# A change to a kernel

A Trainium2 kernel in raw Bass. Each change is traced through the code before it is run; then its result is given, and at the end why.

## The inputs

From the reference program:

~~~python
kernel_name = 'mk_macaron_d1_jaxref_r8_eb19ef'
_drawn_inputs = setup_inputs
def setup_inputs(seed: int=0):
    np.random.seed(seed)
    _w = jnp.asarray
    def _L0_attn_setup():
        import jax, jax.numpy as jnp
        import numpy as np
        B, T, C, H = (4, 256, 128, 16)
        D = C // H
        SCALE = float(np.sqrt(C / H))
        key = jax.random.key(seed)
        ks = jax.random.split(key, 6)
        s = 0.02
        return {'X': jax.random.normal(ks[0], (B, T, C), dtype=jnp.float32), 'Wq': jax.random.normal(ks[1], (C, C), dtype=jnp.float32) * s, 'Wk': jax.random.normal(ks[2], (C, C), dtype=jnp.float32) * s, 'Wv': jax.random.normal(ks[3], (C, C), dtype=jnp.float32) * s, 'Wo': jax.random.normal(ks[4], (C, C), dtype=jnp.float32) * s, 'bo': jax.random.normal(ks[5], (C,), dtype=jnp.float32) * s}
    _L0_attn_in = _L0_attn_setup()
    def _L0_ffn_setup():
        import jax, jax.numpy as jnp
        import numpy as np
        BLOCK = 16
        _GRID = jnp.array([0.0, 0.5, 1.0, 1.5, 2.0, 3.0, 4.0, 6.0], dtype=jnp.float32)
        _MID = jnp.array([0.25, 0.75, 1.25, 1.75, 2.5, 3.5, 5.0], dtype=jnp.float32)
        def fp4_quant_dequant(x):
            shape = x.shape
            xb = x.reshape(shape[:-1] + (shape[-1] // BLOCK, BLOCK))
            scale = jnp.max(jnp.abs(xb), axis=-1, keepdims=True) / 6.0
            scale = jnp.maximum(scale, jnp.float32(1e-12))
            xn = xb / scale
            idx = jnp.searchsorted(_MID, jnp.abs(xn))
            q = _GRID[idx] * jnp.sign(xn) * scale
            return q.reshape(shape)
        def fp4_linear(x, w):
            xq = fp4_quant_dequant(x)
            wq = fp4_quant_dequant(w)
            return jnp.einsum('bsk,nk->bsn', xq, wq)
        key = jax.random.key(seed)
        k1, k2, k3, k4 = jax.random.split(key, 4)
        H, I = (128, 352)
        x = jax.random.normal(k1, (4, 512, H), dtype=jnp.float32)
        w_gate = jax.random.normal(k2, (I, H), dtype=jnp.float32) * 0.02
        w_up = jax.random.normal(k3, (I, H), dtype=jnp.float32) * 0.02
        w_down = jax.random.normal(k4, (H, I), dtype=jnp.float32) * 0.02
        return {'x': x, 'w_gate': w_gate, 'w_up': w_up, 'w_down': w_down}
    _L0_ffn_in = _L0_ffn_setup()
    _d = {'L0_attn_X': _L0_attn_in['X'], 'L0_attn_Wq': _L0_attn_in['Wq'], 'L0_attn_Wk': _L0_attn_in['Wk'], 'L0_attn_Wv': _L0_attn_in['Wv'], 'L0_attn_Wo': _L0_attn_in['Wo'], 'L0_attn_bo': _L0_attn_in['bo'], 'L0_ffn_w_gate': _L0_ffn_in['w_gate'], 'L0_ffn_w_up': _L0_ffn_in['w_up'], 'L0_ffn_w_down': _L0_ffn_in['w_down']}
    _x0 = _d['L0_attn_X']
    _d['L0_attn_X'] = jax.random.normal(jax.random.fold_in(jax.random.key(seed), 1), (16, 256, 128), dtype=_x0.dtype)
    del _x0
    return _d
def setup_inputs(seed=0):
    import zlib
    import numpy as np
    out = dict(_drawn_inputs(seed))
    spreads = {}
    factors = {'L0_attn_Wq': 8.0,
     'L0_attn_Wk': 8.0,
     'L0_attn_Wv': 7.223,
     'L0_attn_Wo': 7.073,
     'L0_ffn_w_gate': 5.66,
     'L0_ffn_w_up': 5.501,
     'L0_ffn_w_down': 5.522}
    for name, (base, spread) in spreads.items():
        noise = np.random.default_rng([zlib.crc32(name.encode()), seed]).standard_normal(out[name].shape)
        drawn = base * np.exp(spread * noise) if base else spread * noise
        out[name] = jnp.asarray(drawn.astype(out[name].dtype))
    for name, factor in factors.items():
        out[name] = (out[name] * factor).astype(out[name].dtype)
    return out
~~~

## The kernel

This version passes the check below. Parts that the changes do not touch are left out, as marked.

~~~python
from contextlib import ExitStack
import numpy as np
import concourse.bass as bass
from concourse import mybir
F32 = mybir.dt.float32
BF16 = mybir.dt.bfloat16
I16 = mybir.dt.int16
ALU = mybir.AluOpType
ACT = mybir.ActivationFunctionType
AX_X = mybir.AxisListType.X
P = 128
T = 256
NT = T // P
H = 16
D = 8
BLOCK = 16
# ... lines 17 to 22 stand in the diff
SROWS = QROWS + NM_PARTS
MASK_RUN = 5
MASK_ROWS = -(-T // MASK_RUN)
MASK_POWER = 25
ROWS = SROWS + MASK_ROWS
VW = 32
SLOT = VW // 2
# ... lines 30 to 46 left out
)) for step in steps.split()}
# ... lines 48 to 54 left out
ALONE = FFN_LAG["hq"] - FFN_LAG["xq"]
LAST_ORDER = "hT0 dn0 hT1 dn1".split()
HALF_STEPS = 9
ATT_LAG = {step: lag for lag, steps in enumerate((
    "lnS lnA lnE",
# ... lines 60 to 74 stand in the diff
OT_TURNS = 2
XT_TURNS = 2
NM_TURNS = ATT_UNROLL - 1
NM_BUFFERS = 2
FFN1_END = 13
WEIGHTS_BUSY = 13
X_BUSY = ({2: 10, 11: 6, 12: 6, 13: 3, 14: 3, 15: 3}, {1: 14, 2: 8, 3: 6})
NM_BUSY = {0: 8, 1: 5}
FFN_TURN = " ".join(f"f.{step}" for step in FFN_ORDER)
WARM = """
f.hT0 f.xT lnN f.hT1 f.xq f.gu0 xT xTc f.lnV f.gu1 qk c1 third f.hq f.h0 f.h1 lnS lnA split lnE f.xr f.lnS f.dn0 f.hr f.lnN f.dn1 v c2 stack
"""
FIRST_SCORES = """
third f.hT0 f.xT lnN f.hT1 f.xq f.gu0 xT xTc f.gu1 qk c1 f.dn0 f.dn1 f.hq f.h0 f.h1 split f.hr f.xr v c2 stack
# ... lines 89 to 100 stand in the diff
"""
SECOND_GATES = "f.xT f.xq f.gu0 oT0 f.gu1 f.hq n0 f.xr f.h0 f.h1 f.hr f.lnN f.xa"
THIRD_GATES = "f.hs f.xT f.xq f.gu0 oT1 f.gu1 f.hq n1"
THIRD_PRODUCTS = "f.xr f.h0 f.h1 f.hr f.lnN f.xa yT"
FOURTH_GATES = "f.hs f.hT0 f.xT f.hT1 f.xq f.gu0 yTc f.gu1 wo f.dn0 f.hq wa"
FOURTH_PRODUCTS = "f.xr f.h0 sS f.h1 sA sE f.lnN f.xa f.hr f.dn1"
ATT_TO_FFN = [(0, 16, FULL.replace("ST4", "f.lnN f.xa ST4")), (1, 17, FULL.replace("ST4", "f.lnN f.xa ST4")), (None, 18, FULL), (None, 19, FULL),
              (1, 20, LAST_PROBS), (2, 20, LAST_RESIDUAL), (2, 21, LAST_VALUES), (3, 22, SECOND_GATES),
              (4, 22, THIRD_GATES), (None, 21, "sS sA sE"), (4, 22, THIRD_PRODUCTS), (5, 22, FOURTH_GATES), (5, 22, FOURTH_PRODUCTS)]
VECTOR_COPIES = {"oc0": (14, 15), "oc1": (14,), "yTc": (13, 14), "f.xT": (0,)}
WOVEN_THIRDS = 3
BEHIND_EXPS = 12
# ... lines 113 to 123 stand in the diff
SERIES.update({f"AV{g}": ("AV", g, GROUPS) for g in range(GROUPS)})
def count(step, b):
    name, n, length = SERIES[step]
    return name, length * b + n + 1
def bank_user_before(step, it, batches):
    at = ATT_ORDER.index(step)
    users = [s for s in ATT_ORDER if ATT_BANK.get(s) == ATT_BANK[step]]
    earlier = [s for s in users if ATT_ORDER.index(s) < at][::-1]
    later = [s for s in users if ATT_ORDER.index(s) >= at][::-1]
    if not isinstance(it, int):
        s, back = (earlier[0], 0) if earlier else (later[0], 1)
        return s, it - back - ATT_LAG[s]
    for back in range(it + 1):
        for s in (earlier if back == 0 else users[::-1]):
            if 0 <= it - back - ATT_LAG[s] < batches:
                return s, it - back - ATT_LAG[s]
    return None
def first(b, n):
    return isinstance(b, int) and b < n
def in_tail(c, b):
    return isinstance(b, int) and (b, c) in TAIL
def scores_taken_before(bank, b, c):
    k = TAIL.index((b, c))
    earlier = [n for n in range(k) if TAIL_BANKS[n] == bank]
    if earlier:
# ... lines 149 to 157 left out
    return isinstance(b, int) and b in VECTOR_COPIES[step]
def wait_apart(eng, semaphore, n, passed):
    eng.wait_ge(semaphore, n)
    if not isinstance(n, int):
        eng.sem_inc(passed, 1)
class Pipeline:
    def __init__(self, order, lag, unroll, batches, steps, end=None):
        self.order, self.lag, self.unroll, self.batches, self.steps = order, lag, unroll, batches, steps
# ... lines 166 to 177 left out
        for it in its:
# ... lines 179 to 183 left out
def all_phases(eng, ffn1, att, ffn2, last, done=0):
# ... lines 185 to 204 left out
        for it in {turn[n] for turn in turns} - {None}:
            for step, lag in pipeline.lag.items():
                assert (pipeline is ffn, it, step) in woven or not 0 <= it - lag < pipeline.batches, (it, step)
def macaron_kernel(nc, X, Wq, Wk, Wv, Wo, bo, Wg, Wu, Wd, out):
    NB, _, C = X.shape
# ... lines 210 to 220 left out
    with ctx:
        def sb(name, shape, dt=F32, home=ctx):
            return home.enter_context(nc.sbuf_tensor(name, shape, dt))
        def sem(name):
            return ctx.enter_context(nc.semaphore(name))
        x_all = sb("x_all", [P, NB, NT, C])
        ident = sb("ident", [P, P])
        ident_bf = sb("ident_bf", [P, P], BF16)
# ... lines 229 to 251 left out
        class NormBuffers:
            def __init__(self, n, turns, kept=1):
# ... lines 254 to 263 left out
                self.shift_ready = sem(f"{n}_shift_ready")
                self.out_ready = sem(f"{n}_out_ready")
# ... lines 266 to 282 left out
        aln = NormBuffers("aln", 1)
        gln = NormBuffers("gln", 0, NB)
        a_xT = sb("a_xT", [P, XT_TURNS, T])
        qk_rest = sb("qk_rest", [P, 2 * T])
        qk_parts = sb("qk_parts", [P, PART_TURNS, PARTS, 2 * T], BF16)
# ... lines 288 to 300 stand in the diff
        q_dram = nc.dram_tensor("q_parts", (ATT_UNROLL, PARTS, D, H, T), BF16, kind="Internal").ap()
        k_dram = nc.dram_tensor("k_parts", (ATT_UNROLL, 2 * PARTS - 1, D, H, T), BF16, kind="Internal").ap()
        banks = [ctx.enter_context(nc.psum_tensor(f"bank{i}", [P, 512], F32)) for i in range(8)]
        s0, s1, s2, st0, st1, ot0, at0, at1 = banks
        att_ps = {"s0": s0, "s1": s1, "s2": s2, "st0": st0, "st1": st1, "ot0": ot0, "at0": at0, "at1": at1}
# ... lines 306 to 315 left out
        x_loaded = [sem(f"x_loaded{i}") for i in range(len(X_CHUNKS))]
        w_cleared, w_loaded, wd_loaded, wa_loaded, bias_loaded = (
            sem("w_cleared"), sem("w_loaded"), sem("wd_loaded"), sem("wa_loaded"), sem("bias_loaded"))
        v_cleared = sem("v_cleared")
        wqk_ready, consts, ones_ready, ones_stacked = sem("wqk_ready"), sem("consts"), sem("ones_ready"), sem("ones_stacked")
        mask_q_ready, mask_k_ready, masks_stacked = sem("mask_q_ready"), sem("mask_k_ready"), sem("masks_stacked")
        wT_filled, wT_read = sem("wT_filled"), sem("wT_read")
        h_half_ready, x_amax_ready = sem("h_half_ready"), sem("x_amax_ready")
        f_sum_ready, f_squares_ready, f_var_ready = sem("f_sum_ready"), sem("f_squares_ready"), sem("f_var_ready")
        f_xT_filled, f_xT_read = sem("f_xT_filled"), sem("f_xT_read")
        gu_filled = [sem(f"gu{j}_filled") for j in range(NT)]
        silu_ready = [sem(f"gu{j}_silu_ready") for j in range(NT)]
        h_ready = [sem(f"gu{j}_h_ready") for j in range(NT)]
        hT_filled = [sem(f"hT{j}_filled") for j in range(NT)]
        hT_read = [sem(f"hT{j}_read") for j in range(NT)]
        dn_filled, x_ready = sem("dn_filled"), sem("x_ready")
        series = sorted({name for name, _, _ in SERIES.values()})
        filled = {k: sem(f"{k}_filled") for k in series}
        taken = {k: sem(f"{k}_taken") for k in series}
# ... lines 335 to 341 stand in the diff
        last_dn = (st1, ot0)
        def halved(base, b):
            return base and isinstance(b, int) and b == LAST
        def alone(b):
            return isinstance(b, int) and b + ALONE >= NB
        passed_act = sem("passed_act")
        passed_sp, passed_pool, passed_dve, passed_pe = sem("passed_sp"), sem("passed_pool"), sem("passed_dve"), sem("passed_pe")
        CONSTS = 8
        block = ctx.enter_context(nc.Block())
        @block.sync
        def _(sp):
            def load_x(n):
                lo, hi = X_CHUNKS[n]
                sp.dma_start(x_all[:, lo:hi], x_dram[:, lo:hi]).then_inc(x_loaded[n], 16)
            load_x(0)
            raw = w_raw[:, :].rearrange("p (t c) -> p t c", c=P)
            for n, w in ((0, Wg), (KT, Wu)):
                sp.dma_start(raw[:, n:n + KT - 1, :], w[0:(KT - 1) * P, :].rearrange("(t p) c -> p t c", p=P)).then_inc(w_loaded, 16)
                sp.dma_start(raw[0:KLAST, n + KT - 1, :], w[(KT - 1) * P:I, :]).then_inc(w_loaded, 16)
            load_x(1)
            sp.dma_start(w_raw[:, wn_gu:wn_gu + I], Wd).then_inc(wd_loaded, 16)
            load_x(2)
            for n, w in enumerate((Wq, Wk, Wv, Wo)):
                sp.dma_start(wqkvo[:, n, :], w).then_inc(wa_loaded, 16)
# ... lines 366 to 371 left out
            sp.wait_ge(ones_ready, 1)
            sp.dma_start(k_stack[QROWS:SROWS, :, :, :].rearrange("p s h t -> p (s h) t"),
                         ones[:, :].unsqueeze(1).to_broadcast([NM_PARTS, ATT_UNROLL * H, T])).then_inc(ones_stacked, 16)
            for stack, rows, ready, steps in ((q_stack, mask_q, mask_q_ready, MASK_RUN + 1), (k_stack, mask_k, mask_k_ready, MASK_RUN + 2)):
                sp.wait_ge(ready, steps)
                sp.dma_start(stack[SROWS:ROWS, :, :, :].rearrange("p s h t -> p (s h) t"),
                             rows[:, :].unsqueeze(1).to_broadcast([MASK_ROWS, ATT_UNROLL * H, T])).then_inc(masks_stacked, 16)
            def stack(b, s, it):
                wait_apart(sp, parts3_ready, b + 1, passed_sp)
                if not first(b, 1):
                    wait_apart(sp, stacks_loaded, 16 * N_LOADED * b, passed_sp)
# ... lines 383 to 385 left out
                wait_apart(sp, parts_stored, 16 * N_STORED * (b + 1), passed_sp)
                if not first(b, ATT_UNROLL):
                    wait_apart(sp, filled["ST"], CHUNKS * (b - ATT_UNROLL + 1), passed_sp)
                part = D * H * T
                for stack, parts, apart in ((q_stack, q_dram[s], 0), (k_stack, k_dram[s], part)):
                    turns = bass.AP(parts.tensor, parts.offset, [[H * T, PARTS * D], [apart, PARTS], [1, H * T]])
                    sp.dma_start(stack[0:QROWS, s], turns).then_inc(stacks_loaded, 16)
                width = HG * P
# ... lines 394 to 405 stand in the diff
            with sp.Fori(0, LAST, 1) as b:
                wait_apart(sp, x_ready, b + NB + 1, passed_sp)
                sp.dma_start(out_dram[:, b, :, :], x_all[:, b, :, :]).then_inc(stored, 16)
            for j in range(NT):
                sp.wait_ge(last_x, j + 1)
                sp.dma_start(out_dram[:, LAST, j, :], x_all[:, LAST, j, :]).then_inc(stored, 16)
            sp.wait_ge(stored, 16 * (LAST + NT))
        @block.gpsimd
        def _(pool):
# ... lines 415 to 418 left out
            nc.gpsimd.memset(ident_bf[:, :], 0.0).then_inc(consts, 1)
# ... lines 420 to 425 left out
            def inverse_std(ln, n):
                pool.wait_ge(ln.step, LNSTEPS * (n + 1))
                nc.gpsimd.tensor_tensor(ln.mean_neg[:, :], ln.mv[:, :, 0], minus_one[:, :], ALU.mult).then_inc(ln.mean_neg_ready, 1)
                at = n
                if ln.kept == 1:
                    at = 0
# ... lines 432 to 500 left out
            def bias(b, s, it):
                pool.wait_ge(aln.out_ready, NT * (b + 1))
                nc.gpsimd.tensor_tensor(x_all[:, b, :, :], x_all[:, b, :, :], bias2[:, :, :], ALU.add).then_inc(bias_added, 1)
            def mask(c):
                r = c % 3
                heads, stride = (2, T) if r < 2 else (HG, P)
                def f(b, s, it):
                    wait_apart(pool, taken["ST"], CHUNKS * b + c + 1, passed_pool)
                    v = probs[:, c, :].rearrange("p (h q) -> p h q", q=stride)[:, :, 0:P]
                    nc.gpsimd.affine_select(out=v, in_=v, compare_op=ALU.is_ge, fill=0.0, base=0,
                                            pattern=[[0, heads], [1, P]], channel_multiplier=-1).then_inc(masked, 1)
# ... lines 512 to 540 left out
        def _(act):
            def norm_apply(ln, by, turn, n, b, out_used):
# ... lines 543 to 545 left out
                at = 0 if by.kept == 1 else b
# ... lines 547 to 591 left out
                    def f(b, s, it):
                        act.wait_ge(gu_filled[j], b + base + 1)
                        if base or not first(b, 1):
                            act.wait_ge(h_ready[j], b + base)
                        nc.scalar.activation(f_silu[:, j, :], ps.gate[j][:, 0:I], ACT.Silu).then_inc(silu_ready[j], 1)
                    return f
                def h_copy(j):
                    def f(b, s, it):
                        act.wait_ge(hT_filled[j], b + base + 1)
                        if base or not first(b, 1):
                            act.wait_ge(dn_filled, b + base)
                        cols = slice(P * j, P * j + P)
                        nc.scalar.copy(f_hT[:, 0:KT - 1, cols],
                                       ps.hT[:, 0:(KT - 1) * P].rearrange("p (t c) -> p t c", c=P)).then_inc(hT_read[j], 1)
                        nc.scalar.copy(f_hT[0:KLAST, KT - 1, cols], ps.hT[0:KLAST, (KT - 1) * P:KT * P]).then_inc(hT_read[j], 1)
# ... lines 607 to 614 left out
            def wait_filled(step, b):
                k, n = count(step, b)
                act.wait_ge(filled[k], n)
                return att_ps[ATT_BANK[step]], taken[k]
            def a_norm(b, s, it):
                norm_apply(aln, aln, 0, b, b, (filled["xT"], b) if not first(b, 1) else None)
            def a_x_copy(b, s, it):
                ps, done = wait_filled("xT", b)
                if not first(b, XT_TURNS):
                    act.wait_ge(filled["v"], b - XT_TURNS + 1)
                nc.scalar.copy(a_xT[:, s % XT_TURNS, :], ps[:, 0:T]).then_inc(done, 1)
            def first_parts(b, s, it):
                ps, _ = wait_filled("qk", b)
                if not first(b, PART_TURNS):
                    act.wait_ge(parts_stored, 16 * N_STORED * (b - PART_TURNS + 1))
                nc.scalar.copy(qk_parts[:, s % PART_TURNS, 0, :], ps[:, :]).then_inc(parts1_ready, 1)
            def second_parts(b, s, it):
                act.wait_ge(taken["qk"], b + 1)
                nc.scalar.copy(qk_parts[:, s % PART_TURNS, 1, :], qk_rest[:, :]).then_inc(parts2_ready, 1)
            def v_copy(b, s, it):
                ps, done = wait_filled("v", b)
                if first(b, 1):
                    act.wait_ge(consts, CONSTS)
                if not first(b, ATT_UNROLL):
# ... lines 639 to 649 stand in the diff
                    ps, done = wait_filled(f"ST{c}", b)
                    if in_tail(c, b):
                        ps = att_ps[TAIL_BANKS[TAIL.index((b, c))]]
                    if not first(b, 1):
                        act.wait_ge(filled["AV"], GROUPS * (b - 1) + g + 1)
                    nc.scalar.activation(probs[:, c, :], ps[:, :], ACT.Exp, scale=SCALE).then_inc(done, 1)
                return f
            def o_copy(pair):
                def f(b, s, it):
                    if copied_by_vector(f"oc{pair}", b):
                        return
                    act.wait_ge(filled["AV"], GROUPS * b + 2 * pair + 2)
                    if not first(b, OT_TURNS):
                        act.wait_ge(filled["oT"], NT * (b - OT_TURNS + 1))
                    nc.scalar.copy(oT[:, s % OT_TURNS, pair, :], att_ps[AV_BANK][:, 0:T]).then_inc(taken["AV"], 1)
                return f
            def y_copy(b, s, it):
                if copied_by_vector("yTc", b):
                    return
                ps, done = wait_filled("yT", b)
                if not first(b, 1):
                    act.wait_ge(filled["wo"], b)
                nc.scalar.copy(yT[:, :], ps[:, 0:T]).then_inc(done, 1)
# ... lines 673 to 675 left out
            ffn1.peeled([0, 1, 2])
            act.wait_ge(wT_filled, 1)
            for n in range(2):
                nc.scalar.copy(wguT[:, n, :], banks[n][:, 0:I]).then_inc(wT_read, 1)
            ffn1.peeled([3, 4])
# ... lines 681 to 687 stand in the diff
                def f():
                    act.wait_ge(last_filled, j + 1)
                    nc.scalar.copy(x_all[:, LAST, j, :], last_dn[j][:, 0:C]).then_inc(last_x, 1)
                return f
            last = {f"hT{j}": lambda j=j: ffn2.steps[f"hT{j}"](LAST, LAST % FFN_UNROLL, ffn2.stop - 1) for j in range(NT)}
# ... lines 693 to 695 left out
        def _(dve):
# ... lines 697 to 699 left out
            def quantise(*jobs, x_with_amax=None):
# ... lines 701 to 704 left out
                for q, s, n, src, released, ready in jobs:
                    if q is not x_with_amax:
                        for source in ready:
                            dve.wait_ge(*source)
                        nc.vector.tensor_reduce(q.amax[:, :], blocks(q, src), AX_X, ALU.max, apply_absolute_value=True).then_inc(q.step, 1)
# ... lines 710 to 726 left out
                for q, s, n, src, released, ready in jobs:
                    wait(q, n, 4)
                    upper = q.normed[:, :].bitcast(I16).rearrange("p (n two) -> p n two", two=2)[:, :, 1]
# ... lines 730 to 754 left out
            def norm_variance(ln, n):
                dve.wait_ge(ln.step, LNSTEPS * n + 2 * NT)
                nc.vector.tensor_scalar(ln.var_eps[:, :], ln.mv[:, :, 1], EPS, None, ALU.add).then_inc(ln.step, 1)
# ... lines 758 to 771 left out
            def quantise_half(j, s):
# ... lines 773 to 789 left out
                upper = q.normed[:, cols].bitcast(I16).rearrange("p (n two) -> p n two", two=2)[:, :, 1]
# ... lines 791 to 840 left out
                    def f(b, s, it):
                        n = b + base
                        dve.wait_ge(silu_ready[j], n + 1)
                        if base or not first(b, 1):
                            dve.wait_ge(hquant.step, QSTEPS * (n - 1) + NORMED)
                        nc.vector.tensor_tensor(f_h[:, j, :], f_silu[:, j, :], ps.up[j][:, 0:I], ALU.mult).then_inc(h_ready[j], 1)
# ... lines 847 to 863 left out
            def wait_filled(step, b):
                k, n = count(step, b)
                dve.wait_ge(filled[k], n)
                return att_ps[ATT_BANK[step]], taken[k]
# ... lines 868 to 870 left out
            def rest(b, s, it):
                dve.wait_ge(parts1_ready, b + 1)
                if not first(b, 1):
                    dve.wait_ge(parts3_ready, b)
                nc.vector.tensor_tensor(qk_rest[:, :], att_ps[ATT_BANK["qk"]][:, :], qk_parts[:, s % PART_TURNS, 0, :],
                                        ALU.subtract).then_inc(taken["qk"], 1)
            def row_max(c):
# ... lines 878 to 892 stand in the diff
                    v = ps[:, 0:H * SLOT].rearrange("p (h w) -> p h w", w=SLOT)
                    if not first(b, 1):
                        dve.wait_ge(filled["yT"], b)
                    nc.vector.reciprocal(row_inv[:, j, :], v[:, :, D]).then_inc(inv_ready, 1)
                    dve.wait_ge(inv_ready, NT * b + j + 1)
                    nc.vector.tensor_tensor(y[:, j, :].rearrange("p (h d) -> p h d", d=D), v[:, :, 0:D],
                                            row_inv[:, j, :].unsqueeze(2).to_broadcast([P, H, D]), ALU.mult).then_inc(done, 1)
                return f
            def wo_add(b, s, it):
                ps, done = wait_filled("wo", b)
# ... lines 903 to 905 left out
            def o_copy(pair):
                def f(b, s, it):
                    if copied_by_vector(f"oc{pair}", b):
                        dve.wait_ge(filled["AV"], GROUPS * b + 2 * pair + 2)
                        dve.wait_ge(filled["oT"], NT * (b - OT_TURNS + 1))
                        nc.vector.tensor_copy(oT[:, s % OT_TURNS, pair, :], att_ps[AV_BANK][:, 0:T]).then_inc(taken["AV"], 1)
                return f
            def y_copy(b, s, it):
                if copied_by_vector("yTc", b):
                    ps, done = wait_filled("yT", b)
                    dve.wait_ge(filled["wo"], b)
                    nc.vector.tensor_copy(yT[:, :], ps[:, 0:T]).then_inc(done, 1)
            def out_stats(b, s, it):
                wait_apart(dve, taken["wo"], b + 1, passed_dve)
                norm_stats(gln, b, b)
# ... lines 921 to 927 stand in the diff
            all_phases(dve, ffn1, Pipeline(ATT_ORDER, ATT_LAG, ATT_UNROLL, NB, steps), ffn2, {})
        @block.tensor
        def _(pe):
            def keep_busy(bank, times):
                for _ in range(times):
                    nc.tensor.matmul(bank[:, :], zeros_bf[:, 0, :], zeros_bf[:, :, :].rearrange("p h k -> p (h k)"), start=True, stop=True)
# ... lines 934 to 949 left out
                    last = nc.tensor.transpose(banks[7][0:rows, C * t:C * t + C], wd[:, t, 0:rows], ident[:, :])
                last.then_inc(wT_filled, 1)
            def ffn(base, ps):
                def x_transpose(b, s, it):
# ... lines 954 to 960 stand in the diff
                    if isinstance(b, int):
                        keep_busy(ps.xT, X_BUSY[n // NB].get(b, 0))
                    pe.wait_ge(xquant.ready, n + 1)
                    for j in range(NT):
                        last = nc.tensor.transpose(ps.xT[:, P * j:P * j + P], xquant.out[:, s, C * j:C * j + C], ident[:, :])
                    last.then_inc(f_xT_filled, 1)
                def gate_up(j):
                    def f(b, s, it):
                        n = b + base
                        if base and first(b, 1):
                            for bank in (("s0", "s1"), ("s2",))[j]:
                                pe.wait_ge(taken["ST"], last_scores_in(bank))
                        pe.wait_ge(f_xT_read, n + 1)
                        if base or not first(b, 1):
                            pe.wait_ge(h_ready[j], n)
                        x = f_xT[:, s, P * j:P * j + P]
                        nc.tensor.matmul(ps.gate[j][:, 0:I], x, wguT[:, 0, :], start=True, stop=True)
                        nc.tensor.matmul(ps.up[j][:, 0:I], x, wguT[:, 1, :], start=True, stop=True).then_inc(gu_filled[j], 1)
                    return f
                def h_transpose(j):
                    def f(b, s, it):
                        n = b + base
                        if base and first(b, 1):
                            pe.wait_ge(taken["ST"], CHUNKS * NB)
                        if halved(base, b):
                            pe.wait_ge(last_ready, j + 1)
                        elif base and j == 0:
                            pe.wait_ge(h_half_ready, b + 1)
                        else:
                            pe.wait_ge(hquant.ready, n + 1)
                        if j:
                            pe.wait_ge(hT_read[0], 2 * (n + 1))
                        elif base or not first(b, 1):
                            pe.wait_ge(hT_read[1], 2 * n)
                        for t in range(KT):
                            k = P if t < KT - 1 else KLAST
                            last = nc.tensor.transpose(ps.hT[0:k, P * t:P * t + P],
                                                       hquant.out[:, s, I * j + P * t:I * j + P * t + k], ident[:, :])
                        last.then_inc(hT_filled[j], 1)
# ... lines 1000 to 1007 left out
                    def f():
                        pe.wait_ge(x_ready, 2 * NB - 1)
                        down_half(last_dn[j][:, 0:C], LAST, 2 * NB - 1, j).then_inc(last_filled, 1)
                    return f
                def down(j):
                    def f(b, s, it):
                        n = b + base
                        if j == 0:
                            if not base and first(b, 1):
                                pe.wait_ge(wT_read, 4)
                            if base or not first(b, 1):
                                pe.wait_ge(x_ready, n)
                            if base and first(b, 1):
                                pe.wait_ge(taken["ST"], CHUNKS * NB)
                        last = down_half(ps.dn[:, C * j:C * j + C], b, n, j)
                        if j == NT - 1:
                            last.then_inc(dn_filled, 1)
# ... lines 1025 to 1031 left out
            def bank_for(step, b, it):
                user = bank_user_before(step, it, NB)
                if user:
                    k, n = count(*user)
                    pe.wait_ge(taken[k], n)
                elif ATT_BANK[step] == "st1":
                    pe.wait_ge(f_xT_read, NB)
                elif ATT_BANK[step] in ("s0", "s1", "s2", "st0"):
                    for ready in h_ready:
                        pe.wait_ge(ready, NB)
                elif ATT_BANK[step] == "at0":
                    pe.wait_ge(x_ready, NB)
                return att_ps[ATT_BANK[step]], filled[SERIES[step][0]]
            def a_x_transpose(b, s, it):
                ps, done = bank_for("xT", b, it)
                pe.wait_ge(aln.out_ready, NT * (b + 1))
# ... lines 1048 to 1050 left out
            def qk(b, s, it):
# ... lines 1052 to 1054 left out
                pe.wait_ge(taken["xT"], b + 1)
                for n in range(2):
                    last = nc.tensor.matmul(ps[:, T * n:T * n + T], wqk[:, n].rearrange("c d h -> c (d h)"), a_xT[:, s % XT_TURNS, :], start=True, stop=True)
                last.then_inc(done, 1)
            def v(b, s, it):
                ps, done = bank_for("v", b, it)
                pe.wait_ge(taken["xT"], b + 1)
                for j in range(NT):
# ... lines 1063 to 1069 stand in the diff
                    if c == 0 and first(b, 1):
                        pe.wait_ge(ones_stacked, 16)
                        pe.wait_ge(masks_stacked, 16 * 2)
                    if c == 0:
                        pe.wait_ge(stacks_loaded, 16 * N_LOADED * (b + 1))
                    for h in range(n):
                        last = nc.tensor.matmul(ps[:, keys * h:keys * h + keys], q_stack[0:ROWS, s, h0 + h, P * j:P * j + P],
# ... lines 1077 to 1091 stand in the diff
                    if in_tail(c, b):
                        bank = TAIL_BANKS[TAIL.index((b, c))]
                        name, n = scores_taken_before(bank, b, c)
                        pe.wait_ge(taken[name], n)
# ... lines 1096 to 1103 stand in the diff
                        last = nc.tensor.matmul(ps[:, w * n:w * n + w], k_stack[0:SROWS, s, HG * g + h, k0:k0 + P],
                                                q_stack[0:SROWS, s, HG * g + h, q0:T], start=True, stop=True)
                    last.then_inc(done, 1)
                return f
            def attend(g):
                pair, half = g // 2, g % 2
                def window(s, j, i):
                    head = 2 * HG * pair + 2 * i + half
                    at = VW * head + (0 if half else SLOT)
                    return v_stack[:, s, j, at:at + VW]
                def f(b, s, it):
                    ps = att_ps[AV_BANK]
                    if half == 0:
                        if g == 0 and first(b, 1):
                            pe.wait_ge(x_ready, NB)
                        else:
                            pe.wait_ge(taken["AV"], PAIRS * b + pair)
                    if g == 0:
                        pe.wait_ge(taken["v"], b + 1)
                    pe.wait_ge(masked, CHUNKS * b + 3 * g + 3)
# ... lines 1124 to 1132 left out
                    last.then_inc(filled["AV"], 1)
                return f
            def o_transpose(j):
                def f(b, s, it):
                    ps, done = bank_for(f"oT{j}", b, it)
                    pe.wait_ge(taken["AV"], PAIRS * (b + 1))
                    for g in range(PAIRS):
                        last = nc.tensor.transpose(ps[:, P * g:P * g + P], oT[:, s % OT_TURNS, g, P * j:P * j + P], ident[:, :])
                    last.then_inc(done, 1)
                return f
            def y_transpose(b, s, it):
                ps, done = bank_for("yT", b, it)
                pe.wait_ge(taken["oT"], NT * (b + 1))
                for j in range(NT):
                    last = nc.tensor.transpose(ps[:, P * j:P * j + P], y[:, j, :], ident[:, :])
                last.then_inc(done, 1)
            def wo(b, s, it):
                ps, done = bank_for("wo", b, it)
                pe.wait_ge(taken["yT"], b + 1)
# ... lines 1152 to 1158 stand in the diff
            steps.update({f"oT{j}": o_transpose(j) for j in range(NT)})
            (ffn1, _), (ffn2, last) = ffn(0, ffn1_ps), ffn(NB, ffn2_ps)
            ffn1.peeled(range(5))
            transpose_down()
            all_phases(pe, ffn1, Pipeline(ATT_ORDER, ATT_LAG, ATT_UNROLL, NB, steps), ffn2, last, 5)
# ... lines 1164 to 1181 left out
~~~

## The check

Each version is built for the chip and then run in the instruction-level simulator with its race detector on. The run must end, and the outputs must be finite and agree with the reference within bounds. A version can fail by a data race, a semaphore race, a deadlock, NaN or inf, wrong values, a read of memory that it has not written, or a refusal by the build. The simulator fills memory that was never written with NaN and refuses most reads of bytes that still belong to an earlier tile.

## Change 1, to the kernel above

~~~diff
--- before.py
+++ after.py
@@ -17,6 +17,9 @@
 HG = 4
 GROUPS = H // HG
 CHUNKS = 3 * GROUPS
+HALVES = 2
+HH = H // HALVES
+S_BLOCKS = [block for g in range(GROUPS) for block in ((0, HG * g, HG), (1, HG * g, 2), (1, HG * g + 2, 2))]
 PARTS = 3
 QROWS = PARTS * PARTS * D
 NM_PARTS = 2
@@ -60,15 +63,15 @@
     "lnN bias xT xTc qk c1 split c2",
     "third stack v",
     "",
-    "S0 S1 S2 S3 S4 S5 S6 S7 S8 S9 S10 S11",
-    "nmS nm ST0 ST1 ST2 ST3 ST4",
+    "S0 S1 S2 S3 S4 S5 S6 S7 S8 S9 S10 S11 ns0 nm0",
+    "ns1 nm1 ST0 ST1 ST2 ST3 ST4",
     "ST5 ST6 ST7 ST8 ST9 ST10 ST11 AV0 AV1 AV2 AV3 oc0 oc1",
     "oT0 oT1 n0 n1 yT yTc wo wa sS sA sE",
 )) for step in steps.split()}
 ATT_ORDER = """
-nmS ST5 S0 oT0 third  ST6 n0 S1  ST7 nm lnN S2 stack  ST8 S3 oT1 n1 AV0 AV1 bias
-ST9 oc0 xT S4  ST10 xTc lnS S5 yT  yTc ST11 lnA S6  ST0 lnE S7 wo qk c1
-ST1 wa S8  ST2 split S9 AV2 AV3  ST3 c2 oc1 sS S10 v  ST4 sA S11 sE
+ns1 ST5 S0 oT0 third  ST6 n0 S1  ST7 nm1 lnN S2 stack  ST8 S3 oT1 n1 AV0 AV1 bias
+ST9 oc0 xT S4  ST10 xTc lnS S5 yT  yTc ns0 ST11 lnA S6  ST0 lnE S7 wo qk c1
+ST1 wa S8  ST2 split S9 nm0 AV2 AV3  ST3 c2 oc1 sS S10 v  ST4 sA S11 sE
 """.split()
 ATT_UNROLL = 4
 PART_TURNS = 2
@@ -89,12 +92,12 @@
 """
 FIRST_REST = "f.hT0 f.hT1 f.dn0 f.dn1 f.hq f.hr"
 REST_TRANSPOSES = "f.hT0 f.hT1 f.dn0 f.dn1"
-REST_SCORES = "S0 S1 S2 lnS S3 f.hT0 S4 lnA S5 f.hT1 S6 lnE S7 f.dn0 S8 f.dn1 S9 S10 S11"
+REST_SCORES = "S0 S1 S2 lnS S3 f.hT0 S4 lnA S5 f.hT1 S6 lnE S7 f.dn0 S8 ns0 f.dn1 S9 S10 nm0 S11"
 FULL = " ".join(ATT_ORDER)
 FFN_TO_ATT = [(13, None, FFN_TURN), (14, 0, WARM), (15, 1, WARM), (16, 2, WARM), (17, 3, WARM), (18, 4, FIRST_SCORES),
               (19, None, FIRST_REST), (20, None, REST_TRANSPOSES), (21, 4, REST_SCORES), (None, 1, "bias"), (None, 2, "bias"),
               (None, 3, "bias"), (None, 4, "bias"), (None, 5, FULL), (None, 6, FULL), (None, 7, FULL)]
-LAST_PROBS = "nmS ST5 oT0 n0  ST6 nm f.xq  ST7 oT1  ST8  ST9 n1  ST10  ST11 AV0 yT f.xr"
+LAST_PROBS = "ns1 ST5 oT0 n0  ST6 nm1 f.xq  ST7 oT1  ST8  ST9 n1  ST10  ST11 AV0 yT f.xr"
 LAST_RESIDUAL = "f.lnN f.xa  ST0  ST1 AV1 oc0 yTc  ST2 AV2  ST3  ST4 AV3 wo f.xq oc1 wa sS sA sE"
 LAST_VALUES = """
 ST5  ST6 f.xT  ST7 oT0 n0  ST8  ST9 AV0  ST10  ST11 f.xr f.gu0 AV1 f.gu1 oT1 n1 oc0 yT yTc AV2 AV3 f.h0 wo f.h1 wa oc1
@@ -113,11 +116,12 @@
 TAIL = [(14, c) for c in range(5, CHUNKS)] + [(15, c) for c in range(CHUNKS)]
 TAIL_BANKS = "st1 st0 s0 s1 s2 st1 st0 s0 s1 s2 st1 st0 s2 st1 st0 s2 st1 st0 st1".split()
 assert sorted(FFN_ORDER) == sorted(FFN_LAG) and sorted(FFN2_ORDER) == sorted(FFN2_LAG) and sorted(ATT_ORDER) == sorted(ATT_LAG)
-ATT_BANK = {"oT0": "at0", "oT1": "at0", "yT": "at0", "wo": "at0", "nm": "at1", "xT": "at1", "qk": "at1", "v": "at1"}
+ATT_BANK = {"oT0": "at0", "oT1": "at0", "yT": "at0", "wo": "at0", "nm0": "at1", "nm1": "at1", "xT": "at1", "qk": "at1", "v": "at1"}
 ATT_BANK.update({f"S{c}": f"s{c % 3}" for c in range(CHUNKS)})
 ATT_BANK.update({f"ST{c}": f"st{c % 2}" for c in range(CHUNKS)})
 AV_BANK = "ot0"
-SERIES = {k: (k, 0, 1) for k in ("xT", "qk", "v", "nm", "yT", "wo")}
+SERIES = {k: (k, 0, 1) for k in ("xT", "qk", "v", "yT", "wo")}
+SERIES.update({f"nm{n}": ("nm", n, HALVES) for n in range(HALVES)})
 SERIES.update({f"oT{j}": ("oT", j, NT) for j in range(NT)})
 SERIES.update({f"S{c}": ("S", c, CHUNKS) for c in range(CHUNKS)})
 SERIES.update({f"ST{c}": ("ST", c, CHUNKS) for c in range(CHUNKS)})
@@ -288,13 +292,13 @@
         q_stack = sb("q_stack", [P, ATT_UNROLL, H, T], BF16)
         k_stack = sb("k_stack", [P, ATT_UNROLL, H, T], BF16)
         v_stack = sb("v_stack", [P, ATT_UNROLL, NT, H * VW])
-        nm = sb("nm", [P, NM_BUFFERS, NT, NM_PARTS * H])
-        nmT = sb("nmT", [NM_PARTS * H, ATT_UNROLL, T], BF16)
+        nm = sb("nm", [P, NM_BUFFERS, HALVES, NT, NM_PARTS * HH])
+        nmT = sb("nmT", [NM_PARTS * HH, HALVES, ATT_UNROLL, T], BF16)
         row_inv = sb("row_inv", [P, NT, H])
         y = sb("y", [P, NT, C])
         yT = sb("yT", [P, T])
-        def nm_upper(s, j):
-            return nm[:, s % NM_BUFFERS, j].bitcast(BF16).rearrange("p (w two) -> p w two", two=2)[:, :, 1]
+        def nm_upper(s, half):
+            return nm[:, s % NM_BUFFERS, half].bitcast(BF16).rearrange("p j (w two) -> p j w two", two=2)[:, :, :, 1]
         def v_slots(s, n):
             return v_stack[:, s:s + n].rearrange("p s j (h w) -> p (s j) h w", w=VW)[:, :, :, SLOT:VW]
         v_stack_words = v_stack[:, :, :, :].rearrange("p s j w -> p (s j w)").bitcast(BF16).rearrange("p (n w) -> p n w", w=HG * P)
@@ -335,7 +339,8 @@
         parts1_ready, parts2_ready, parts3_ready = (
             sem("parts1_ready"), sem("parts2_ready"), sem("parts3_ready"))
         parts_stored, stacks_loaded, bias_added = sem("parts_stored"), sem("stacks_loaded"), sem("bias_added")
-        nm_step, nm_loaded, masked, inv_ready = sem("nm_step"), sem("nm_loaded"), sem("masked"), sem("inv_ready")
+        nm_step, masked, inv_ready = sem("nm_step"), sem("masked"), sem("inv_ready")
+        nm_loaded = [sem(f"nm{n}_loaded") for n in range(HALVES)]
         stored = sem("stored")
         last_step, last_ready, last_filled, last_x = sem("last_step"), sem("last_ready"), sem("last_filled"), sem("last_x")
         LAST = NB - 1
@@ -394,12 +399,17 @@
                 sp.dma_start(q_stack[QROWS:SROWS, s].rearrange("p h t -> p (h t)").rearrange("p (n w) -> p n w", w=width),
                              zeros_bf[0:NM_PARTS].rearrange("p h k -> p (h k)").unsqueeze(1)
                              .to_broadcast([NM_PARTS, H * T // width, width])).then_inc(stacks_loaded, 16)
-            def load_nm(b, s, it):
-                wait_apart(sp, taken["nm"], b + 1, passed_sp)
-                if not first(b, NM_TURNS):
-                    wait_apart(sp, filled["ST"], CHUNKS * (b - NM_TURNS + 1), passed_sp)
-                sp.dma_start(q_stack[QROWS:SROWS, s, :, :], nmT[:, s, :]).then_inc(nm_loaded, 16)
-            att = Pipeline(ATT_ORDER, ATT_LAG, ATT_UNROLL, NB, {"stack": stack, "nm": load_nm})
+            def load_nm(half):
+                heads = slice(HH * half, HH * half + HH)
+                def f(b, s, it):
+                    wait_apart(sp, taken["nm"], HALVES * b + half + 1, passed_sp)
+                    if not first(b, 1):
+                        wait_apart(sp, nm_loaded[half], 16 * b, passed_sp)
+                    sp.dma_start(q_stack[QROWS:SROWS, s, heads, :], nmT[:, half, s, :]).then_inc(nm_loaded[half], 16)
+                return f
+            sp_steps = {"stack": stack}
+            sp_steps.update({f"nm{n}": load_nm(n) for n in range(HALVES)})
+            att = Pipeline(ATT_ORDER, ATT_LAG, ATT_UNROLL, NB, sp_steps)
             att.peeled(range(att.start))
             att.loop(sp)
             att.peeled(range(att.end, att.stop))
@@ -639,11 +649,13 @@
                     act.wait_ge(filled["AV"], GROUPS * (b - ATT_UNROLL + 1))
                 nc.scalar.copy(v_slots(s, 1)[:, :, :, 0:D],
                                ps[:, 0:T].rearrange("p (j h d) -> p j h d", j=NT, d=D)).then_inc(done, 1)
-            def nm_copy(b, s, it):
-                ps, done = wait_filled("nm", b)
-                if not first(b, NM_TURNS):
-                    act.wait_ge(nm_loaded, 16 * (b - NM_TURNS + 1))
-                nc.scalar.copy(nmT[:, s, :], ps[0:NM_PARTS * H, 0:P].bitcast(BF16)).then_inc(done, 1)
+            def nm_copy(half):
+                def f(b, s, it):
+                    ps, done = wait_filled(f"nm{half}", b)
+                    if not first(b, NM_TURNS):
+                        act.wait_ge(nm_loaded[half], 16 * (b - NM_TURNS + 1))
+                    nc.scalar.copy(nmT[:, half, s, :], ps[0:NM_PARTS * HH, 0:P].bitcast(BF16)).then_inc(done, 1)
+                return f
             def exp(c):
                 g = c // 3
                 def f(b, s, it):
@@ -681,7 +693,8 @@
             act.wait_ge(wT_filled, 2)
             nc.scalar.mul(wdT[:, 0:KT - 1, :], banks[7][:, 0:(KT - 1) * C].rearrange("p (t c) -> p t c", c=C), 0.5).then_inc(wT_read, 1)
             nc.scalar.mul(wdT[0:KLAST, KT - 1, :], banks[7][0:KLAST, (KT - 1) * C:KT * C], 0.5).then_inc(wT_read, 1)
-            steps = {"lnN": a_norm, "xTc": a_x_copy, "c1": first_parts, "c2": second_parts, "v": v_copy, "nm": nm_copy, "yTc": y_copy}
+            steps = {"lnN": a_norm, "xTc": a_x_copy, "c1": first_parts, "c2": second_parts, "v": v_copy, "yTc": y_copy}
+            steps.update({f"nm{n}": nm_copy(n) for n in range(HALVES)})
             steps.update({f"ST{c}": exp(c) for c in range(CHUNKS)})
             steps.update({f"oc{pair}": o_copy(pair) for pair in range(PAIRS)})
             def last_copy(j):
@@ -878,15 +891,18 @@
                 def f(b, s, it):
                     ps, done = wait_filled(f"S{c}", b)
                     if c == 0 and not first(b, NM_BUFFERS):
-                        dve.wait_ge(filled["nm"], b - NM_BUFFERS + 1)
-                    j, h0, n = (0, 4 * c, 4) if c < 4 else (1, 2 * (c - 4), 2)
-                    nc.vector.tensor_reduce(nm[:, s % NM_BUFFERS, j, h0:h0 + n], ps[:, :].rearrange("p (h k) -> p h k", h=n), AX_X,
+                        dve.wait_ge(filled["nm"], HALVES * (b - NM_BUFFERS + 1))
+                    j, h0, n = S_BLOCKS[c]
+                    half, at = h0 // HH, h0 % HH
+                    nc.vector.tensor_reduce(nm[:, s % NM_BUFFERS, half, j, at:at + n], ps[:, :].rearrange("p (h k) -> p h k", h=n), AX_X,
                                             ALU.max, negate=True).then_inc(done, 1)
                 return f
-            def split_max(b, s, it):
-                dve.wait_ge(taken["S"], CHUNKS * (b + 1))
-                upper = nm[:, s % NM_BUFFERS].bitcast(BF16).rearrange("p j (w two) -> p j w two", two=2)[:, :, :, 1]
-                nc.vector.tensor_tensor(upper[:, :, H:], nm[:, s % NM_BUFFERS, :, 0:H], upper[:, :, 0:H], ALU.subtract).then_inc(nm_step, 1)
+            def split_max(half):
+                def f(b, s, it):
+                    dve.wait_ge(taken["S"], CHUNKS * b + CHUNKS // HALVES * (half + 1))
+                    upper = nm_upper(s, half)
+                    nc.vector.tensor_tensor(upper[:, :, HH:], nm[:, s % NM_BUFFERS, half, :, 0:HH], upper[:, :, 0:HH], ALU.subtract).then_inc(nm_step, 1)
+                return f
             def normalise(j):
                 def f(b, s, it):
                     ps, done = wait_filled(f"oT{j}", b)
@@ -921,7 +937,7 @@
             ffn1, ffn2 = ffn(0, ffn1_ps), ffn(NB, ffn2_ps)
             steps = {"sS": out_stats, "sA": lambda b, s, it: norm_aggregate(gln, b),
                      "sE": lambda b, s, it: norm_variance(gln, b), "lnS": a_stats, "lnA": lambda b, s, it: norm_aggregate(aln, b),
-                     "lnE": lambda b, s, it: norm_variance(aln, b), "split": rest, "nmS": split_max, "wa": wo_add, "yTc": y_copy}
+                     "lnE": lambda b, s, it: norm_variance(aln, b), "split": rest, "ns0": split_max(0), "ns1": split_max(1), "wa": wo_add, "yTc": y_copy}
             steps.update({f"S{c}": row_max(c) for c in range(CHUNKS)})
             steps.update({f"n{j}": normalise(j) for j in range(NT)})
             steps.update({f"oc{pair}": o_copy(pair) for pair in range(PAIRS)})
@@ -954,7 +970,7 @@
                     n = b + base
                     if base:
                         if first(b, 1):
-                            pe.wait_ge(taken["nm"], NB)
+                            pe.wait_ge(taken["nm"], HALVES * NB)
                         pe.wait_ge(silu_ready[1], n)
                     if base or not first(b, 1):
                         pe.wait_ge(f_xT_read, n)
@@ -1063,7 +1079,7 @@
                     last = nc.tensor.matmul(ps[:, C * j:C * j + C], a_xT[:, s % XT_TURNS, P * j:P * j + P], wqkvo[:, 2, :], start=True, stop=True)
                 last.then_inc(done, 1)
             def scores(c):
-                j, h0, n = (0, 4 * c, 4) if c < 4 else (1, 2 * (c - 4), 2)
+                j, h0, n = S_BLOCKS[c]
                 keys = P * (j + 1)
                 def f(b, s, it):
                     ps, done = bank_for(f"S{c}", b, it)
@@ -1077,15 +1093,17 @@
                                                 k_stack[0:ROWS, s, h0 + h, 0:keys], start=True, stop=True)
                     last.then_inc(done, 1)
                 return f
-            def nm_transpose(b, s, it):
-                ps, done = bank_for("nm", b, it)
-                if isinstance(b, int):
-                    keep_busy(ps, NM_BUSY.get(b, 0))
-                wait_apart(pe, nm_step, b + 1, passed_pe)
-                o = ps[0:NM_PARTS * H, 0:P].bitcast(BF16)
-                for j in range(NT):
-                    last = nc.tensor.transpose(o[:, P * j:P * j + P], nm_upper(s, j), ident_bf[:, :])
-                last.then_inc(done, 1)
+            def nm_transpose(half):
+                def f(b, s, it):
+                    ps, done = bank_for(f"nm{half}", b, it)
+                    if half and isinstance(b, int):
+                        keep_busy(ps, NM_BUSY.get(b, 0))
+                    wait_apart(pe, nm_step, HALVES * b + half + 1, passed_pe)
+                    o = ps[0:NM_PARTS * HH, 0:P].bitcast(BF16)
+                    for j in range(NT):
+                        last = nc.tensor.transpose(o[:, P * j:P * j + P], nm_upper(s, half)[:, j], ident_bf[:, :])
+                    last.then_inc(done, 1)
+                return f
             def scores_T(c):
                 g, r = c // 3, c % 3
                 def f(b, s, it):
@@ -1096,8 +1114,8 @@
                         ps, done = att_ps[bank], filled["ST"]
                     else:
                         ps, done = bank_for(f"ST{c}", b, it)
-                    if c == 0:
-                        pe.wait_ge(nm_loaded, 16 * (b + 1))
+                    if c % (CHUNKS // HALVES) == 0:
+                        pe.wait_ge(nm_loaded[c // (CHUNKS // HALVES)], 16 * (b + 1))
                     heads, k0, q0 = (range(2 * r, 2 * r + 2), 0, 0) if r < 2 else (range(HG), P, P)
                     w = T - q0
                     for n, h in enumerate(heads):
@@ -1152,7 +1170,8 @@
                 for j in range(NT):
                     last = nc.tensor.matmul(ps[:, C * j:C * j + C], yT[:, P * j:P * j + P], wqkvo[:, 3, :], start=True, stop=True)
                 last.then_inc(done, 1)
-            steps = {"xT": a_x_transpose, "qk": qk, "v": v, "nm": nm_transpose, "yT": y_transpose, "wo": wo}
+            steps = {"xT": a_x_transpose, "qk": qk, "v": v, "yT": y_transpose, "wo": wo}
+            steps.update({f"nm{n}": nm_transpose(n) for n in range(HALVES)})
             steps.update({f"S{c}": scores(c) for c in range(CHUNKS)})
             steps.update({f"ST{c}": scores_T(c) for c in range(CHUNKS)})
             steps.update({f"AV{g}": attend(g) for g in range(GROUPS)})
~~~

### Trace

1. The diff, hunk by hunk:
- Constants: `HALVES = 2`, `HH = 8`, and `S_BLOCKS`, which gives each score chunk its (row tile, first head, heads).
- `ATT_LAG`/`ATT_ORDER`: `nmS`/`nm` become `ns0`/`nm0` (grouped with S) and `ns1`/`nm1`.
- `REST_SCORES` gains `ns0` and `nm0`; `LAST_PROBS` is renamed.
- `ATT_BANK`: `nm0` and `nm1` are in `at1`. `SERIES`: `nm` has length 2.
- Buffers: `nm` is [P,2,2,2,16] and `nmT` is [16,2,4,256] bf16. `nm_upper` takes a half.
- Semaphores: `nm_loaded` becomes a list of two.
- SP `load_nm(half)` has new waits. ACT gets `nm_copy(half)`.
- DVE: `row_max` indices and `split_max(half)`. The second FFN waits for `HALVES * NB`.
- PE: `scores`, `nm_transpose(half)`, `scores_T` waits and the step tables.

2. Chunk mapping. `S_BLOCKS` gives S0=(0,0,4), S1=(1,0,2), S2=(1,2,2), S3=(0,4,4), S4=(1,4,2), S5=(1,6,2). S6 to S11 repeat this for heads 8 to 15. Does `ns0` wait for exactly the chunks of heads 0 to 7? It waits for `CHUNKS * b + 6`: 6 at b=0, 90 at b=7, 186 at b=15. S0 to S5 are precisely those heads. Half 1 waits for 12, 96 and 192. The mapping and counts agree.

3. The `nm` tile. `at = h0 % HH` is 0, 2, 4 or 6, with n at most 4, so writes end at column 8. `split_max` writes the upper bf16 of words 8 to 15, and the transpose reads upper halves of words 0 to 15. Every byte read is written. `nm` remains 512 bytes per partition, because 2·2·2·16·4 = 512. Reuse at b=2 waits for `filled["nm"]` of 2, both halves of batch 0, which closes the overwrite.

4. `nmT` and the load. The transpose writes 16 partitions by 256 bf16 in `at1`, bf16 in and bf16 out. The copy fills `nmT[:, half, s, :]`. The DMA pairs [2,8,256] with [16,256], both 4096 elements, in the order part, head, query. `nmT` grows by 2 KiB per partition, and the total cannot be formed from the printed lines.

5. Does dropping SP's `filled["ST"]` wait in `load_nm` expose `q_stack`? Slot s at batch b was last read by ST of b-4. `stack` of b, earlier on SP, waits for `CHUNKS * (b - ATT_UNROLL + 1)`, which is 12 at b=4 and 144 at b=15. That covers the readers. The zero fill precedes `nm0` through `stacks_loaded`, S, `taken["S"]`, `nm_step` and `taken["nm"]`. The load of heads 0 to 7 may run beside S6 to S11, which read heads 8 to 15, so the bytes are disjoint.

6. `nm_loaded`. Each half has one semaphore. The wait for `16 * b` before its next DMA keeps one transfer in flight per semaphore, so the Trainium skill's warning on DMA about two in-flight transfers filling one count is met. `scores_T` waits for half 0 at c=0 and half 1 at c=6. ST0 to ST5 use groups 0 and 1, which are heads 0 to 7. These waits match the data.

7. Bank `at1` in steady state. Its users in `ATT_ORDER` are nm1, xT, qk, nm0, v. Lags from the table: xT and qk 1, v 2, nm0 4 (with the S steps), nm1 5. At it=7 the PE runs nm1(2), xT(6), qk(6), nm0(3), v(5). `nm0` waits for qk's taker, xT for nm1's, and v for nm0(3), count 2·3+1 = 7. Each is issued earlier in the same trip. nm1(3) follows in trip 8 and waits for v(5). The `nm` series stays in order: 7 is nm0(3), 8 is nm1(3).

8. Do the hand-written peeled orders respect that user order? `bank_user_before` orders users by `ATT_ORDER`, whereas the turn list decides actual issue. The turns for it=4, the later `bias` turn apart, are `(18, 4, FIRST_SCORES)` and then, after two turns without attention, `(21, 4, REST_SCORES)`. `FIRST_SCORES` ends `... split f.hr f.xr v c2 stack`. `REST_SCORES` is `S0 ... S8 ns0 f.dn1 S9 S10 nm0 S11`. So at it=4, `v` is issued before `nm0`.

9. Evaluate PE `v` at it=4, batch 4-2 = 2: `ps, done = bank_for("v", b, it)`. In `bank_user_before("v", 4, 16)`, `it` is an integer and `earlier` is [nm0, qk, xT, nm1]. At back=0 the first candidate is nm0 with `it - back - ATT_LAG[s]` = 4-0-4 = 0. The test `0 <= 0 < 16` holds, so the function returns ("nm0", 0).

10. `count("nm0", 0)` is ("nm", 2·0+0+1) = ("nm", 1), so PE executes `pe.wait_ge(taken["nm"], 1)`. Who raises `taken["nm"]`? Only ACT's `nm_copy`, after `wait_filled("nm0", 0)`, needing `filled["nm"]` at 1. That increment is on the last transpose in PE's `nm_transpose(0)` for batch 0. Is it issued anywhere before this `v`? For it=0 to 3 the batch is negative, and neither WARM nor `FIRST_SCORES` names `nm0`. Its first occurrence is in `REST_SCORES`, behind the blocked wait on the same PE stream.

11. Could the earlier code have met this too? There `nm` had lag 5, so at it=4 its batch was -1 and invalid, and the search fell to qk(3), already issued in `FIRST_SCORES`. Moving `nm0` to lag 4 makes the candidate valid. At it=3 it is still -1, so WARM is unaffected. The body of `all_phases` is left out, but the printed turn list gives these orders.

12. Consequence: PE stops at v(2). ACT's v copy of batch 2 never gets `filled["v"]`, and no engine can raise `taken["nm"]`, since S0 and `nm0` sit behind the stuck wait. The cycle is independent of timing.

13. Ranking. The data mapping, the halves' loads and slot reuse close under their waits. The growth of `nmT` is a small unproved space risk. The wait of v(2) for a later transpose on its own queue is certain on every schedule and comes before any output of attention. The expected first failure is a deadlock.

Verdict before the run: it deadlocks (chance of passing: 4 in 100).

### Result

The version deadlocked.

~~~text
DeadlockException: Deadlock detected!
simulate(): machine quiescent with 14 timeline(s) still parked — deadlock:
  Core 0: PE waits for ACT, ACT waits for PE.
  The program has branches, so an instruction said to be still to come may never run.
  Core 0: PE is stuck at I-6033 (EventSemaphore, just before kernel.py:1079): nm_taken (Sem177) is 0 and must be >= 1. ACT I-2110 (TensorCopy, kernel.py:657) would add 1, but comes 23 instructions after I-2076, where ACT is stuck; 23 more instructions would add to it.
  Core 0: ACT is stuck at I-2076 (TensorCopy, kernel.py:6
~~~

## Trying a fix

Steps 8 to 12 found it: PE I-6033 is `v` of batch 2 at `it` 4, with `nm_taken` at 0 of 1, and ACT I-2110 is the `nm0` copy. ACT's stuck line is cut. `v` must follow `nm0` in the hand-written order too.

~~~diff
--- before.py
+++ after.py
@@ -89,9 +89,9 @@
 """
 FIRST_SCORES = """
-third f.hT0 f.xT lnN f.hT1 f.xq f.gu0 xT xTc f.gu1 qk c1 f.dn0 f.dn1 f.hq f.h0 f.h1 split f.hr f.xr v c2 stack
+third f.hT0 f.xT lnN f.hT1 f.xq f.gu0 xT xTc f.gu1 qk c1 f.dn0 f.dn1 f.hq f.h0 f.h1 split f.hr f.xr c2 stack
 """
 FIRST_REST = "f.hT0 f.hT1 f.dn0 f.dn1 f.hq f.hr"
 REST_TRANSPOSES = "f.hT0 f.hT1 f.dn0 f.dn1"
-REST_SCORES = "S0 S1 S2 lnS S3 f.hT0 S4 lnA S5 f.hT1 S6 lnE S7 f.dn0 S8 ns0 f.dn1 S9 S10 nm0 S11"
+REST_SCORES = "S0 S1 S2 lnS S3 f.hT0 S4 lnA S5 f.hT1 S6 lnE S7 f.dn0 S8 ns0 f.dn1 S9 S10 nm0 S11 v"
 FULL = " ".join(ATT_ORDER)
 FFN_TO_ATT = [(13, None, FFN_TURN), (14, 0, WARM), (15, 1, WARM), (16, 2, WARM), (17, 3, WARM), (18, 4, FIRST_SCORES),
~~~

At `it` 4 the bank `at1` is then used in the order xT(3), qk(3), nm0(0), v(2), as `bank_user_before` assumes, and nm1(0) at `it` 5 follows v(2). The copy xTc(4) needs three `filled["v"]`, and v(2) still precedes it. No count or space changes. The remaining risk is a left-out rule in `all_phases`, or a race in the halves' loads that the deadlock hid. Chance of passing: 84 in 100.

The patched version passed the check.

The run confirms the order that the forecast gave and ends the deadlock; no race in the halves' loads showed either, though the patched version was not run on a chip. The patch cures the fault: the waited-for `nm0` is now issued first. It gives up issuing `v` of batch 2 ahead of that trip's score steps. Putting `nm0` after `v` in `ATT_ORDER` is another place to mend, untried.

## Why change 1 failed

The rule comes from the code: a bank wait must name a user that PE really issued earlier, but `bank_user_before` reads "earlier" from `ATT_ORDER`, not from the turn list. Before the change `qk` was the nearest earlier user of `v`, so the two orders agreed here.

A chip would hang too, since the instruction that would raise the semaphore can never be reached. The Trainium skill's page on debugging hangs lists unsatisfiable semaphore waits as a cause (not run).

The trace in hindsight. The verdict before the run was right. Steps 8 to 10 decided it: issue order in the turn list, the search returning ("nm0", 0), and the wait for 1.

Step 11 is false in "the search fell to qk(3)". The old `nm` batch was indeed -1, but `nm` stood before `xT` and `qk` in the old `ATT_ORDER`. The reversed list was qk, xT, nm, so qk(3) was returned first and `nm` was never tested. Placement between `qk` and `v` in `ATT_ORDER`, lag 4, and `nm0` standing after `v` in the turn list made the fault together.

Step 11 also leans on the left-out body of `all_phases`; the message, which places the stuck wait at `v`, bears out that order, and so does the patched version, which passed once `v` followed `nm0` in the turn list. The space doubt of step 4 is settled as far as the build goes, because the version reached simulation.

To carry over. When a step sharing a PSUM bank is moved in the steady order or in a hand-ordered trip, or given another lag, compute the bank predecessor for each hand-ordered peeled trip and check that the same engine issues it before the wait.
